# A change to a kernel

A Trainium2 kernel in raw Bass. Each change is traced through the code before it is run; then its result is given, and at the end why.

## The inputs

From the reference program:

~~~python
kernel_name = 'mk_conv_attn_hybrid_d2_conv_nhwc96_34fee0'
~~~

The reference program's inputs, by name, type and shape:

~~~text
x: float32 [8, 56, 56, 96]
L0_conv_ln1_w: float32 [96]
L0_conv_ln1_b: float32 [96]
L0_conv_in_proj_w: float32 [384, 96]
L0_conv_conv_w: float32 [192, 1, 3, 3]
L0_conv_conv_b: float32 [192]
L0_conv_x_proj_w: float32 [4, 38, 192]
L0_conv_dt_proj_w: float32 [4, 192, 6]
L0_conv_dt_proj_b: float32 [4, 192]
L0_conv_A_logs: float32 [768, 16]
L0_conv_Ds: float32 [768]
L0_conv_out_norm_w: float32 [192]
L0_conv_out_norm_b: float32 [192]
L0_conv_out_proj_w: float32 [96, 192]
L0_conv_ln2_w: float32 [96]
L0_conv_ln2_b: float32 [96]
L0_conv_fc1_w: float32 [384, 96]
L0_conv_fc1_b: float32 [384]
L0_conv_fc2_w: float32 [96, 384]
L0_conv_fc2_b: float32 [96]
L1_attn_Wqkv: float32 [96, 288]
L1_attn_bqkv: float32 [288]
L1_attn_Wff: float32 [96, 96]
L1_attn_bff: float32 [96]
L1_ffn_W1: float32 [384, 96]
L1_ffn_b1: float32 [384]
L1_ffn_W2: float32 [96, 384]
L1_ffn_b2: float32 [96]
~~~

## The kernel

This version passes the check below. Parts that the changes do not touch are left out, as marked.

~~~python
from contextlib import ExitStack
import concourse.bass as bass
from concourse import mybir
from concourse.bass import ds
F32 = mybir.dt.float32
BF16 = mybir.dt.bfloat16
F16 = mybir.dt.float16
E5M2 = mybir.dt.float8e5
ALU = mybir.AluOpType
ACT = mybir.ActivationFunctionType
AX_X = mybir.AxisListType.X
C = 96
D = 192
N = 16
K = 4
R = 6
H = W = 56
L = H * W
B = 8
PAIRS = B // 2
HID = 4 * C
TILES = 3
PE_TILES = (0, 2)
TOK = 112
BLK = L // TOK
CH = 4 * TOK
NCH = L // CH
RCH = 7 * W
NRCH = L // RCH
T = 2 * RCH
NT = L // T
STEPS = K * NT
UPS = TILES * N
UB = 4
AHEAD = 4
NB = N // UB
WP = W + 2
PIECES = 2 + TILES
REP = 3 * 2 * N
LOW = REP + 2 * R
LOG_MAX = 64.0
def build(nc, a, out):
    with ExitStack() as ctx:
        def sb(name, shape, dt=F32):
            return ctx.enter_context(nc.sbuf_tensor(name, shape, dt))
        def sem(name):
            return ctx.enter_context(nc.semaphore(name))
        ps = ctx.enter_context(nc.psum_tensor("ps", [128, 8, 512], F32))
        ident = sb("ident", [128, 128])
# ... lines 50 to 59 left out
        chan = sb("chan", [128, TILES, 16])
# ... lines 61 to 83 left out
        xconv = sb("xconv", [128, TILES, L])
        yscan = sb("yscan", [128, TILES, L])
        ARENA = 22850
        arena = sb("arena", [128, ARENA])
        def cut(at, parts, shape, dt=F32):
            n = 1
            for s in shape:
                n *= s
            words = n if dt == F32 else (n + 1) // 2 if dt in (BF16, F16) else (n + 3) // 4
            end = at + words
            assert end <= ARENA, (end, ARENA)
            v = arena[0:parts, at:end]
            if dt != F32:
                v = v.bitcast(dt)[:, 0:n]
            if len(shape) > 1:
                names = "abcd"[:len(shape)]
                v = v.rearrange(f"p ({' '.join(names)}) -> p {' '.join(names)}",
                                **{x: s for x, s in zip(names[1:], shape[1:])})
            return v, end
        xn, at = cut(0, C, [2 * L])
        xt_a = xconv[0:TOK].rearrange("q t l -> q (t l)")[:, 0:2 * BLK * C].rearrange("q (g c) -> q g c", c=C)
        sq_a, at = cut(at, TOK, [2 * BLK, C])
        xpad0, at = cut(at, 128, [H + 2, WP])
        xpad1, at = cut(at, 128, [H + 2, WP])
        xpad = [xpad0, xpad1]
        stat_a, at = cut(at, TOK, [4, 2 * BLK])
        stage_a, at = cut(at, TOK, [2, 4, C])
        dA, at = cut(0, 128, [2, T])
        dBx, at = cut(at, 128, [UB, T])
        hst, at = cut(at, 128, [UB, T])
        prod, at = cut(at, 128, [2, T])
        b_sb, at = cut(at, 128, [2, T])
        dt, at = cut(at, 128, [TILES, T])
        u, at = cut(at, 128, [TILES, T])
        sp_abs, at = cut(at, 128, [T])
        sp_exp, at = cut(at, 128, [T])
        sp_ln, at = cut(at, 128, [T])
        sp_relu, at = cut(at, 128, [T])
        lowrank, at = cut(at, LOW, [T])
        bc, at = cut(at, 96, [2, 2, T], BF16)
        sp_hi, at = cut(at, 96, [T], BF16)
        sp_r1, at = cut(at, 96, [T])
        sp_mid, at = cut(at, 96, [T], BF16)
        xT, at = cut(0, C + 1, [2, L])
        xt, at = cut(at, TOK, [2, BLK, C])
        sq_c0, at = cut(at, 128, [TILES, RCH])
# ... lines 130 to 132 left out
        gate, at = cut(at, 128, [TILES, CH])
        cen, at = cut(at, TOK, [8, C + 1])
        sqt, at = cut(at, TOK, [8, C])
        stat, at = cut(at, TOK, [4, 8])
        lnT, at = cut(at, C + 1, [2, CH])
        gated, _ = cut(at, 128, [TILES, CH])
        hid, at = cut(at, 128, [3, 2, CH])
        y16, at_q = cut(at, 128, [2 * 3, CH], F16)
        xq, at = cut(at_q, C, [2, CH], E5M2)
        hq, at = cut(at, 128, [2 * 3, CH], E5M2)
        o_st, at = cut(at, TOK, [8, C])
        gram_sb, at = cut(gate_at, C + 1, [2, C + 1])
        att1, at = cut(at, C + 1, [2, C])
        att2, at = cut(at, C, [2, C])
        att3 = att1[0:C]
        att_w, at = cut(at, C + 1, [2, C])
        o16, at = cut(at, TOK, [8, C], F16)
        xn_dram = nc.dram_tensor("xn_scratch", [C, 2 * L], F32, kind="Internal").ap()
# ... lines 151 to 155 left out
        ln1_step = sem("ln1_step")
# ... lines 157 to 165 left out
        padded = sem("padded")
        diag_ready = sem("diag_ready")
        conv_ready = sem("conv_ready")
        conv_step = sem("conv_step")
        silu_done = sem("silu_done")
# ... lines 171 to 242 left out
        def open_engine(eng):
            passed[eng.engine] = sem(f"passed_{len(passed)}")
        def apart(eng):
            eng.sem_inc(passed[eng.engine], 1)
        def end_phase(eng, p, i):
            apart(eng)
            eng.drain().then_inc(phase_done, 1)
            eng.wait_ge(phase_done, p * 15 + 5 * (i + 1))
            apart(eng)
        def slot(buf, par, *rest):
            if isinstance(par, int):
                return buf[(slice(None), par, *rest)]
            v = buf[(slice(None), ds(par, 1), *rest)]
            return v.rearrange("p a n -> p (a n)")
        def view(buf, t, k, c):
            at = c if k < 2 else NT - 1 - c
            if k % 2 == 0:
                return buf[:, t, ds(at * T, T)]
            return buf[:, t, :].rearrange("p (h w) -> p w h", w=W)[:, ds(at * (T // H), T // H), :]
        def timed(ap, k):
            if k < 2:
                return ap
            return ap[:, ::-1] if len(ap.shape) == 2 else ap[:, ::-1, ::-1]
        halves_of = (slice(0, 64), slice(64, 128))
        def wide(ap):
            return ap.rearrange("p (w h) -> p w h", h=H)
        def two(bank, n=RCH, parts=128):
            return ps[0:parts, bank:bank + 2, 0:n]
        def halves(ap):
            return ap.rearrange("p (a n) -> p a n", a=2)
        def tokens(bank):
            return ps[0:TOK, bank, 0:4 * C].rearrange("q (n c) -> q n c", n=4)
# ... lines 275 to 297 left out
            def load_tokens(p):
                for s in range(2):
                    sp.dma_start(xt_a[:, s * BLK:(s + 1) * BLK, :],
                                 tok_in[:, ds(p * 2 * BLK + s * BLK, BLK), :]).then_inc(x_loaded[s], 16)
# ... lines 302 to 327 left out
        def _(pool):
            open_engine(pool)
            def rstd(of, into, ready, done, value):
                pool.wait_ge(ready, value)
                apart(pool)
                pool.tensor_tensor(into, of, neg_half[:].to_broadcast([TOK, of.shape[1]]), ALU.pow).then_inc(done, 1)
            pool.wait_ge(rounded, ROUNDED)
            with pool.Fori(0, PAIRS) as p:
# ... lines 336 to 339 left out
                def scaled(k, c, t, group):
                    pool.wait_ge(dt_ready, group + 2)
                    apart(pool)
                    order = wide if k % 2 else (lambda v: v)
                    pool.tensor_tensor(order(timed(u[:, t, :], k)), order(timed(dt[:, t, :], k)),
                                       view(xconv, t, k, c), ALU.mult).then_inc(u_ready, 1)
                def units(base, t, b, prepare=None):
                    for j in range(UB):
                        n = base + b * UB + j
                        pool.wait_ge(b_copied, n + 2)
                        pool.wait_ge(h_ready, n + 1)
                        pool.tensor_tensor(dBx[:, j, :], u[:, t, :], b_sb[:, j % 2, :],
                                           ALU.mult).then_inc(dbx_ready, 1)
                        if prepare and j == 1:
                            prepare()
                def step_body(k, c, nxt):
                    step = p * STEPS + k * NT + c
                    def following():
                        if t < TILES - 1:
                            scaled(k, c, t + 1, step * TILES + t + 1)
                        elif nxt:
                            scaled(*nxt, 0, (step + 1) * TILES)
# ... lines 362 to 383 left out
        def _(act):
# ... lines 385 to 387 left out
            act.activation(negA[:], negA[:], ACT.Exp).then_inc(decay_exp, 1)
            with act.Fori(0, PAIRS) as p:
                for s in range(2):
                    here = slice(s * BLK, (s + 1) * BLK)
                    act.wait_ge(ln1_centred, p * 2 + s + 1)
                    act.activation(sq_a[:, here], xt_a[:, here], ACT.Square).then_inc(ln1_squared, 1)
                with act.Fori(0, NCH) as q:
                    for i in range(2):
                        act.wait_ge(ln1_turned, p * 2 * NCH + q * 2 + (i + 3))
                        apart(act)
                        act.activation(xn[:, ds(q * 2 * CH + i * CH, CH)], ps[0:C, i, 0:CH], ACT.Identity,
                                       bias=cvec[:, 1:2], scale=cvec[:, 0:1]).then_inc(xn_ready, 1)
                for tile in range(2):
                    t = PE_TILES[tile]
                    with act.Fori(0, NRCH // 2) as q:
                        for i in range(2):
                            act.wait_ge(conv_ready, (p * 2 + tile) * NRCH + q * 2 + (i + 1))
                            apart(act)
                            act.activation(xconv[:, t, ds(q * 2 * RCH + i * RCH, RCH)], ps[:, 4 + i, 0:RCH],
                                           ACT.Silu, bias=chan[:, t, 0:1]).then_inc(silu_done, 1)
                    if tile == 0:
                        act.wait_ge(conv_step, p * 9 + 9)
                        apart(act)
                        act.activation(xconv[:, 1], xconv[:, 1], ACT.Silu, bias=chan[:, 1, 0:1])
                end_phase(act, p, 0)
                act.preload_act_table_set("natural_log_exp_and_others")
                def softplus_act(j, k, t, step):
                    group = step * TILES + t
                    bias = dtb[:, k, t:t + 1]
                    if j == 0:
                        act.wait_ge(prep_ready, step * PIECES + t + 3)
                        act.wait_ge(dt_ready, group + 1)
                        act.activation(halves(sp_abs), two(prep_bank), ACT.Abs, bias=bias).then_inc(sp_act, 1)
                        act.activation(halves(sp_relu), two(prep_bank), ACT.Relu, bias=bias).then_inc(prep_free, 1)
                    if j == 1:
                        act.wait_ge(sp_act, group * 4 + 1)
                        act.activation(sp_exp, sp_abs, ACT.Exp, scale=-1.0).then_inc(sp_act, 1)
                    if j == 2:
                        act.wait_ge(sp_act, group * 4 + 2)
                        act.activation(sp_abs, sp_exp, ACT.Copy, bias=1.0).then_inc(sp_act, 1)
                        act.activation(sp_ln, sp_exp, ACT.Ln, bias=1.0).then_inc(sp_act, 1)
                def split_act_part(j, step, which):
                    n = step * 2 + which
                    if j == 0:
                        act.wait_ge(prep_ready, step * PIECES + which + 1)
                        act.wait_ge(split_dve, n * 2 + 1)
                        if which == 0:
                            act.activation(halves(lowrank), two(prep_bank, parts=LOW), ACT.Copy).then_inc(low_ready, 1)
                        act.activation(halves(sp_hi), two(prep_bank, parts=REP), ACT.Copy).then_inc(split_act, 1)
                    if j == UB - 1:
                        act.wait_ge(split_dve, n * 2 + 2)
                        act.activation(sp_mid, sp_r1, ACT.Copy).then_inc(split_act, 1)
                def units(base, k, t, b, prepare=None):
                    for j in range(UB):
                        n = base + b * UB + j
                        act.wait_ge(b_ready, n + 1)
                        act.wait_ge(dbx_ready, n + 1)
                        act.activation(halves(b_sb[:, j % 2, :]), two(b_bank), ACT.Copy).then_inc(b_copied, 1)
                        act.wait_ge(h_ready, n + UB - 1)
                        apart(act)
                        act.activation(dA[:, j % 2, :], dt[:, t, :], ACT.Exp,
                                       scale=negA[:, ds(b * UB + (k * UPS + t * N + j), 1)]).then_inc(dA_ready, 1)
                        if prepare:
                            prepare(j)
                def step_body(k, c, nxt):
                    step = p * STEPS + k * NT + c
                    def early(j):
                        if t == 0:
                            softplus_act(j - 1, k, 1, step)
                        elif nxt and t == 1:
                            split_act_part(j - 1 if j < UB - 1 else j, step + 1, 0)
                        elif nxt:
                            softplus_act(j - 1, nxt[0], 0, step + 1)
                    def late(j):
                        if t == 0:
                            softplus_act(j, k, 2, step)
                        elif nxt and t == 1:
                            split_act_part(j, step + 1, 1)
# ... lines 466 to 483 left out
                with act.Fori(0, NRCH // 2) as q:
# ... lines 485 to 496 left out
                    for i in range(2):
                        act.wait_ge(var_ready, it + (i + 1))
                        act.activation(sq_c[i][:, 0:2], ps[:, 4 * i + 2:4 * i + 4, 0:RCH], ACT.Ln,
                                       bias=eps_col[:, 0:1]).then_inc(ln_taken, 1)
                        for s in range(2):
                            act.activation(sq_c[i][halves_of[s], 2], ps[halves_of[s], 4 * i + 2 + s, 0:RCH], ACT.Ln,
                                           bias=eps_col[halves_of[s], 0:1]).then_inc(ln_taken, 1)
                    for i in range(2):
                        act.wait_ge(ln_taken, (it + (i + 1)) * 3 + 1)
                        act.activation(sq_c[i], sq_c[i], ACT.Exp, scale=-0.5).then_inc(rstd_ready, 1)
                    for i in range(2):
                        act.wait_ge(norm_scaled, it + (i + 3))
                        apart(act)
                        for t in range(TILES):
                            cols = yscan[:, t, ds(q * 2 * RCH + i * RCH, RCH)]
                            act.activation(cols, cols, ACT.Identity, bias=chan[:, t, 3:4],
                                           scale=chan[:, t, 2:3]).then_inc(norm_done, 1)
                def gate_act(it):
                    act.wait_ge(z_ready, it + 1)
                    act.activation(gate, ps[:, 0:3, 0:CH], ACT.Silu).then_inc(gate_ready, 1)
                def mlp_act(q, more):
                    it = p * NCH + q
                    for s in range(2):
                        act.wait_ge(ln2_turned, it * 2 + (s + 1))
                        act.activation(lnT[0:C, s], ps[0:C, 5 + s, 0:CH], ACT.Identity,
                                       bias=cvec[:, 3:4], scale=cvec[:, 2:3]).then_inc(ln2_affine, 1)
                    for s in range(2):
                        act.wait_ge(fc1_ready, it * 2 + (s + 1))
                        for m in range(3):
                            act.activation(hid[:, m, s], ps[:, m + 3 * s, 0:CH], ACT.Gelu_apprx_tanh,
                                           bias=b_f1[:, m:m + 1]).then_inc(gelu_ready, 1)
                    if more:
                        gate_act(it + 1)
# ... lines 530 to 539 left out
                def staged_act(q):
                    it = (p * NCH + q) * 2
                    for s in range(2):
                        act.wait_ge(att_out, it + (s + 1))
                        apart(act)
                        act.activation(lnT[:, s], xT[:, s, ds(q * CH, CH)], ACT.Copy).then_inc(att_staged, 1)
                def quantised_act(q):
                    it = (p * NCH + q) * 2
                    for s in range(2):
                        act.wait_ge(ffn_turned, it + (s + 1))
                        apart(act)
                        act.activation(xq[:, s], ps[0:C, 6 + s, 0:CH], ACT.Copy, saturate=False).then_inc(q_in, 1)
                def ffn_act(q, left):
                    it = (p * NCH + q) * 2
                    for s in range(2):
                        act.wait_ge(q_fc1, it + (s + 1))
                        act.activation(y16[:, 3 * s:3 * s + 3], ps[:, 3 * s:3 * s + 3, 0:CH], ACT.Copy).then_inc(q_fc1_half, 1)
                    if left > 1:
                        staged_act(q + 2)
                    if left:
                        quantised_act(q + 1)
                    for s in range(2):
                        act.wait_ge(q_fc2, it + (s + 1))
                        act.activation(o16[:, 4 * s:4 * s + 4], tokens(3 * s), ACT.Copy).then_inc(q_fc2_half, 1)
# ... lines 564 to 572 left out
        def _(dve):
            open_engine(dve)
            dve.wait_ge(loaded, 16 * len(loads))
            dve.tensor_scalar(negA[:], negA[:], LOG_MAX, None, ALU.min).then_inc(rounded, 1)
            dve.tensor_copy(q_w1[:], staged_w1, saturate=False).then_inc(rounded, 1)
            dve.tensor_copy(q_w2[:], staged_w2, saturate=False).then_inc(rounded, 1)
# ... lines 579 to 584 left out
            dve.memset(neg_half[:], -0.5).then_inc(rounded, 1)
            dve.tensor_reduce(chan[:, :, 1], dsk[:], AX_X, ALU.add).then_inc(rounded, 1)
            dve.wait_ge(rounded, 11)
            dve.tensor_copy(q_b1[:], q_b1r[:]).then_inc(rounded, 1)
            dve.tensor_copy(q_b2[:], q_b2r[:]).then_inc(rounded, 1)
            dve.wait_ge(decay_exp, 1)
            dve.tensor_scalar(negA[:], negA[:], -1.0, None, ALU.mult).then_inc(rounded, 1)
            for counter, ahead in credits:
                dve.sem_inc(counter, ahead)
            with dve.Fori(0, PAIRS) as p:
                images = [slice(s * BLK, (s + 1) * BLK) for s in range(2)]
                step = p * LN1_STEPS
                for s, here in enumerate(images):
                    xx, mean = xt_a[:, here, :], stat_a[:, 0, here]
                    dve.wait_ge(x_loaded[s], p * 16 + 16)
                    dve.tensor_reduce(mean, xx, AX_X, ALU.add).then_inc(ln1_step, 1)
                    dve.wait_ge(ln1_step, step + 2 * s + 1)
                    dve.tensor_scalar(mean, mean, 1.0 / C, None, ALU.mult).then_inc(ln1_step, 1)
                    dve.wait_ge(ln1_step, step + 2 * s + 2)
                    dve.tensor_tensor(xx, xx, mean.unsqueeze(2).to_broadcast([TOK, BLK, C]),
                                      ALU.subtract).then_inc(ln1_centred, 1)
                for t in PE_TILES:
                    for tap in range(9):
                        dve.tensor_scalar(yscan[:, t, tap * 128:(tap + 1) * 128], ident[:],
                                          chan[:, t, 4 + tap:5 + tap], None, ALU.mult).then_inc(diag_ready, 1)
                for s, here in enumerate(images):
                    var = stat_a[:, 1, here]
                    dve.wait_ge(ln1_squared, p * 2 + s + 1)
                    dve.tensor_reduce(var, sq_a[:, here], AX_X, ALU.add).then_inc(ln1_step, 1)
                    dve.wait_ge(ln1_step, step + s + 5)
                    dve.tensor_scalar(var, var, 1.0 / C, 1e-5, ALU.mult, ALU.add).then_inc(ln1_var, 1)
                for n, v in enumerate(xpad):
                    dve.memset(v[:, 0:H + 2:H + 1, :], 0.0).then_inc(ln1_step, 1)
                    dve.wait_ge(ln1_step, step + n + 7)
                    dve.memset(v[:, :, 0:WP:W + 1], 0.0)
                dve.wait_ge(ln1_rstd, p * 2 + 2)
                apart(dve)
                with dve.Fori(0, NCH) as q:
                    for i in range(2):
                        dve.wait_ge(ln1_turned, p * 2 * NCH + q * 2 + (i + 1))
                        dve.tensor_tensor(stage_a[:, i], xt_a[:, ds(q * 8 + i * 4, 4), :],
                                          stat_a[:, 2, ds(q * 8 + i * 4, 4)].unsqueeze(2).to_broadcast([TOK, 4, C]),
                                          ALU.mult).then_inc(ln1_scaled, 1)
                for t in range(TILES):
                    if t == 2:
                        out1 = xconv[:, 1, :].rearrange("p (h w) -> p h w", w=W)
                        dve.wait_ge(padded, (p * TILES + 2) * NRCH + 2)
                        apart(dve)
                        for tap in range(9):
                            dy, dx = divmod(tap, 3)
                            src, weight = xpad1[:, dy:dy + H, dx:dx + W], chan[:, 1, 4 + tap:5 + tap]
                            if tap == 0:
                                dve.tensor_scalar(out1, src, weight, None, ALU.mult).then_inc(conv_step, 1)
                            else:
                                dve.wait_ge(conv_step, p * 9 + tap)
                                dve.scalar_tensor_tensor(out1, src, weight, out1, ALU.mult, ALU.add).then_inc(conv_step, 1)
                        dve.wait_ge(conv_ready, p * 2 * NRCH + NRCH)
                        apart(dve)
                    with dve.Fori(0, NRCH // 2) as q:
                        for i in range(2):
                            dve.wait_ge(inproj_ready, (p * TILES + t) * NRCH + q * 2 + i + 1)
                            apart(dve)
                            dve.tensor_copy(xpad[t % 2][:, ds(q * 14 + i * 7 + 1, 7), 1:1 + W],
                                            ps[:, 2 + i, 0:RCH].rearrange("p (h w) -> p h w", w=W)).then_inc(padded, 1)
                end_phase(dve, p, 0)
                def softplus_dve(j, t, step):
                    group = step * TILES + t
                    if j == 2:
                        dve.wait_ge(sp_act, group * 4 + 4)
                        dve.scalar_tensor_tensor(sp_abs, sp_abs, -1.0, sp_exp, ALU.add, ALU.subtract).then_inc(sp_dve, 1)
                        dve.tensor_tensor(sp_relu, sp_ln, sp_relu, ALU.add).then_inc(sp_dve, 1)
                    if j == 3:
                        dve.wait_ge(sp_dve, group * 2 + 2)
                        dve.tensor_tensor(dt[:, t, :], sp_relu, sp_abs, ALU.subtract).then_inc(dt_ready, 1)
                def split_dve_part(j, par, step, which):
                    n = step * 2 + which
                    if j == 0:
                        dve.wait_ge(split_act, n * 2 + 1)
                        dve.scalar_tensor_tensor(halves(sp_r1), halves(sp_hi), split_mask[:, 0:1],
                                                 two(prep_bank, parts=REP), ALU.mult, ALU.add).then_inc(split_dve, 1)
                    if j == 3:
                        dve.wait_ge(split_act, n * 2 + 2)
                        dve.scalar_tensor_tensor(slot(bc, par, which), sp_mid, split_mask[:, 1:2], sp_r1,
                                                 ALU.mult, ALU.add).then_inc(split_dve, 1)
                def scan(n, j, col):
                    dve.wait_ge(dA_ready, n + 1)
                    dve.wait_ge(dbx_ready, n + 3)
                    dve.wait_ge(prod_ready, n + 1)
                    dve.tensor_tensor_scan(hst[:, j, :], dA[:, j % 2, :], dBx[:, j, :],
                                           carry[:, ds(col, 1)], ALU.mult, ALU.add).then_inc(h_ready, 1)
                def times_c(n, j, col, kept):
                    dve.wait_ge(h_ready, n + 1 + UB)
                    apart(dve)
                    dve.tensor_copy(carry[:, ds(col, 1)], hst[:, j, T - 1:T] if kept else zero_col[:])
                    dve.wait_ge(c_ready, n + 1)
                    dve.wait_ge(prod_used, n + 1)
                    dve.tensor_tensor(halves(prod[:, j % 2, :]), halves(hst[:, j, :]), two(c_bank),
                                      ALU.mult).then_inc(prod_ready, 1)
                def add_y(k, c, t, n):
                    dve.wait_ge(prod_used, n + 2)
# ... lines 685 to 692 left out
                    if k == 0:
                        dve.scalar_tensor_tensor(dst, halves(view(xconv, t, k, c)), chan[:, t, 1:2], src,
                                                 ALU.mult, ALU.add).then_inc(y_added, 1)
                    else:
                        dve.tensor_tensor(dst, dst, src, ALU.add).then_inc(y_added, 1)
                def units(base, col, b, kept, prepare=None):
                    for j in range(UB):
                        if not (isinstance(b, int) and b == 0 and j < 2):
                            scan(base + b * UB + j, j, b * UB + (col + j))
                            times_c(base + b * UB + (j - 1), (j - 1) % UB, b * UB + (col + j - 1), kept)
                        if prepare:
                            prepare(j)
                def step_body(k, c, nxt):
                    step = p * STEPS + k * NT + c
                    def early(j):
                        if t == 0:
                            softplus_dve(j, 1, step)
                        elif nxt and t == 1:
                            split_dve_part(j - 1 if j < UB - 1 else j, (c + 1) % 2, step + 1, 0)
                        elif nxt:
                            softplus_dve(j, 0, step + 1)
                    def late(j):
                        if t == 0:
                            softplus_dve(j, 2, step)
                        elif nxt and t == 1:
                            split_dve_part(j, (c + 1) % 2, step + 1, 1)
# ... lines 719 to 768 left out
                def ln_tokens(steps, done, src, ready, n, gram=None):
                    def four(buf, s):
                        return buf[:, 4 * s:4 * s + 4]
                    def wide_stat(row, s):
                        return four(stat[:, row, :], s).unsqueeze(2).to_broadcast([TOK, 4, C])
# ... lines 774 to 796 left out
                    for s in range(2):
                        dve.wait_ge(ln_rstd, n * 2 + (s + 1))
                        dve.tensor_tensor(four(body, s), four(body, s), wide_stat(2, s), ALU.mult).then_inc(ready, 1)
                dve.memset(xT[C:C + 1, :, :], 1.0).then_inc(ones_set, 1)
                dve.memset(cen[:, :, C:C + 1], 1.0).then_inc(ones_set, 1)
                dve.wait_ge(ones_set, p * 2 + 2)
                dve.wait_ge(c_loaded, p * 32 + 32)
                dve.wait_ge(norm_done, (p * NRCH + NRCH) * TILES)
                apart(dve)
                def gated_dve(q):
                    it = p * NCH + q
                    dve.wait_ge(gate_ready, it + 1)
                    dve.tensor_tensor(gated, gate, yscan[:, :, ds(q * CH, CH)], ALU.mult).then_inc(gated_ready, 1)
                def mlp_dve(q, more):
                    it = p * NCH + q
                    done = it * LN_STEPS
                    def res(s):
                        return xt[:, s, ds(q * 4, 4), :]
                    for s in range(2):
                        dve.wait_ge(outproj_ready, it * 2 + (s + 1))
                        dve.tensor_tensor(res(s), res(s), tokens(3 + s), ALU.add).then_inc(ln_step, 1)
                    ln_tokens(ln_step, done + 2, res, ln2_ready, p * 3 * NCH + q * 2, it * 2)
                    for s in range(2):
                        dve.wait_ge(fc2_ready, it * 2 + (s + 1))
                        dve.tensor_tensor(res(s), res(s), tokens((6, 3)[s]), ALU.add).then_inc(ln_step, 1)
                    for s in range(2):
                        dve.wait_ge(ln_step, done + (s + 13))
                        dve.tensor_tensor(res(s), res(s), b_f2[:].unsqueeze(1).to_broadcast([TOK, 4, C]),
                                          ALU.add).then_inc(ln_step, 1)
                    ln_tokens(ln_step, done + 16, res, tok_ready, p * 3 * NCH + q * 2 + 1)
                    if more:
# ... lines 828 to 832 left out
                def pair_of(bank, parts, n=C, pitch=C):
                    return ps[0:parts, bank, 0:2 * pitch].rearrange("p (s n) -> p s n", s=2)[:, :, 0:n]
# ... lines 835 to 839 left out
                dve.tensor_tensor(att2, pair_of(1, C), hmask[:].unsqueeze(1).to_broadcast([C, 2, C]),
                                  ALU.mult).then_inc(att_dve, 1)
                dve.wait_ge(att_pe, p * 4 + 3)
                dve.tensor_copy(att3, pair_of(2, C)).then_inc(att_dve, 1)
                dve.wait_ge(att_pe, p * 4 + 4)
                dve.tensor_tensor(att_w, pair_of(3, C + 1), b_ff[:].unsqueeze(1).to_broadcast([C + 1, 2, C]),
                                  ALU.add).then_inc(att_dve, 1)
                def attended_dve(q):
                    it = p * NCH + q
                    def res(s):
                        return xt[:, s, ds(q * 4, 4), :]
                    for s in range(2):
                        dve.wait_ge(att_out, it * 2 + (s + 3))
                        dve.tensor_tensor(res(s), res(s), tokens(6 + s), ALU.add).then_inc(att_step, 1)
                    ln_tokens(att_step, it * ATT_STEPS + 2, res, ffn_ready, p * 3 * NCH + 2 * NCH + q)
                def hidden_dve(q):
                    it = p * NCH + q
                    for s in range(2):
                        dve.wait_ge(q_fc1_half, it * 2 + (s + 1))
                        for m in range(3):
                            dve.tensor_scalar(y16[:, m + 3 * s], y16[:, m + 3 * s], q_b1[:, m:m + 1], None,
                                              ALU.add).then_inc(hidden_step, 1)
                    for s in range(2):
                        dve.wait_ge(hidden_step, it * 6 + (3 * s + 3))
                        apart(dve)
                        dve.tensor_scalar(hq[:, 3 * s:3 * s + 3], y16[:, 3 * s:3 * s + 3], 0.0, None, ALU.max,
                                          saturate=False).then_inc(q_hidden, 1)
                def result_dve(q):
                    it = p * NCH + q
                    for s in range(2):
                        here = o16[:, 4 * s:4 * s + 4]
                        dve.wait_ge(q_fc2_half, it * 2 + (s + 3))
                        dve.tensor_tensor(here, here, q_b2[:].unsqueeze(1).to_broadcast([TOK, 4, C]),
                                          ALU.add).then_inc(result_step, 1)
                    dve.wait_ge(stored, it * 32 + 1)
                    for s in range(2):
                        dve.wait_ge(result_step, it * 2 + (1 + s))
                        dve.tensor_tensor(o_st[:, 4 * s:4 * s + 4], xt[:, s, ds(q * 4, 4), :], o16[:, 4 * s:4 * s + 4],
                                          ALU.add).then_inc(result_ready, 1)
                attended_dve(0)
                attended_dve(1)
# ... lines 881 to 890 left out
        def _(pe):
            open_engine(pe)
            pe.wait_ge(loaded, 16 * len(loads))
            pe.wait_ge(rounded, ROUNDED)
            with pe.Fori(0, PAIRS) as p:
                with pe.Fori(0, NCH) as q:
                    for i in range(2):
                        pe.wait_ge(ln1_scaled, p * 2 * NCH + q * 2 + (i + 1))
                        pe.wait_ge(xn_ready, p * 2 * NCH + q * 2 + (i + 1))
                        for j in range(4):
                            mm = pe.transpose(ps[0:C, i, j * TOK:(j + 1) * TOK], stage_a[:, i, j, :],
                                              ident[0:TOK, 0:TOK])
                        mm.then_inc(ln1_turned, 1)
                pe.wait_ge(xn_ready, p * 2 * NCH + 2 * NCH + 2)
                pe.wait_ge(diag_ready, p * 18 + 18)
                apart(pe)
                def in_proj(t):
                    with pe.Fori(0, NRCH // 2) as q:
                        for i in range(2):
                            pe.wait_ge(padded, (p * TILES + t) * NRCH + q * 2 + (i + 1))
                            col = q * 2 * RCH + i * RCH
                            dst = ps[:, 2 + i, 0:RCH]
                            if t < 2:
                                mm = pe.matmul(dst, w_in[:, 0:128], xn[:, ds(col + t * L, RCH)], start=True, stop=True)
                            else:
                                pe.matmul(dst, w_x2[:, 0, :], xn[:, ds(col, RCH)], start=True, stop=False)
                                mm = pe.matmul(dst, w_x2[:, 1, :], xn[:, ds(col + L, RCH)], start=False, stop=True)
                            mm.then_inc(inproj_ready, 1)
                for tile, t in enumerate(PE_TILES):
                    in_proj(t)
                    if t == 0:
                        in_proj(1)
                    pe.wait_ge(padded, (p * TILES + t) * NRCH + NRCH + 2)
                    apart(pe)
                    with pe.Fori(0, NRCH // 2) as q:
                        for i in range(2):
                            pe.wait_ge(silu_done, (p * 2 + tile) * NRCH + q * 2 + (i + 1))
                            for tap in range(9):
                                dy, dx = divmod(tap, 3)
                                mm = pe.matmul(ps[:, 4 + i, 0:RCH].rearrange("p (h w) -> p h w", w=W),
                                               yscan[:, t, tap * 128:(tap + 1) * 128],
                                               xpad[t % 2][:, ds(q * 14 + (i * 7 + dy), 7), dx:dx + W],
                                               start=(tap == 0), stop=(tap == 8))
                            mm.then_inc(conv_ready, 1)
                end_phase(pe, p, 0)
                def xproj(h, k, c, step, which):
                    if h == 0:
                        if which == 0:
                            pe.wait_ge(prep_free, step * TILES + 1)
                        else:
                            pe.wait_ge(split_dve, step * 4 + 2)
                    lo, n = (0, LOW) if which == 0 else (LOW, REP)
                    dst = timed(ps[0:n, prep_bank + (h if k < 2 else 1 - h), 0:RCH], k)
                    for t in range(TILES):
                        mm = pe.matmul(dst, w_xp[:, k, t, lo:lo + n], half_view(k, c, t, h),
                                       start=(t == 0), stop=(t == TILES - 1))
                    if h == 1:
                        mm.then_inc(prep_ready, 1)
                def half_view(k, c, t, h):
                    v = view(xconv, t, k, c)
                    return v[:, h * (T // H // 2):(h + 1) * (T // H // 2), :] if k % 2 else v[:, h * RCH:(h + 1) * RCH]
                def dtproj(h, k, t, step):
                    if h == 0:
                        if t == 0:
                            pe.wait_ge(split_dve, step * 4 + 4)
                        else:
                            pe.wait_ge(prep_free, step * TILES + t + 1)
                        pe.wait_ge(low_ready, step + 1)
                    mm = pe.matmul(ps[:, prep_bank + h, 0:RCH], w_dt[:, k, t, :],
                                   lowrank[:, h * RCH:(h + 1) * RCH], start=True, stop=True)
                    if h == 1:
                        mm.then_inc(prep_ready, 1)
                def spread(n, idx, par, which):
                    bank, done, free = ((b_bank, b_ready, b_copied), (c_bank, c_ready, prod_ready))[which]
                    pe.wait_ge(free, n + (1 if which == 0 else UB))
                    if isinstance(idx, int):
                        pick = sel[:, idx % UPS, :]
                    else:
                        pick = sel[:, ds(idx, 1), :].rearrange("p a c -> p (a c)")
                    for h in range(2):
                        mm = pe.matmul(ps[:, bank + h, 0:RCH], pick,
                                       slot(bc, par, which, slice(h * RCH, (h + 1) * RCH)), start=True, stop=True)
                    mm.then_inc(done, 1)
                def total(n, i):
                    pe.wait_ge(prod_ready, n + 1 + UB)
                    for h in range(2):
                        mm = pe.matmul(ps[:, y_bank + h, 0:RCH], ident[:], prod[:, i, h * RCH:(h + 1) * RCH],
                                       start=False, stop=False, skip_group_check=True)
                    mm.then_inc(prod_used, 1)
                def units(step, base, t, b, par, next_par, prepare=None):
                    for j in range(UB):
                        n = base + b * UB + j
# ... lines 983 to 1001 left out
                    def early(j):
                        h = j - 2
                        if h >= 0 and t == 0:
                            dtproj(h, k, 2, step)
                        elif h >= 0 and nxt and t == 1:
                            xproj(h, *nxt, step + 1, 1)
                    def late(h):
                        if nxt and h < 2:
                            if t == 0:
                                xproj(h, *nxt, step + 1, 0)
                            else:
                                dtproj(h, nxt[0], t - 1, step + 1)
# ... lines 1014 to 1033 left out
                end_phase(pe, p, 1)
                def average(bank, src, done):
                    for s in range(2):
                        pe.matmul(ps[:, bank + s, 0:RCH], avg[:, 0, :], src(s), start=True, stop=False)
                        mm = pe.matmul(ps[:, bank + s, 0:RCH], avg[:, 1 + s, :], src(2), start=False, stop=True)
                    mm.then_inc(done, 1)
# ... lines 1040 to 1048 left out
                def turn(s, bank, done):
                    for n in range(4):
                        mm = pe.transpose(ps[0:C, bank, n * TOK:(n + 1) * TOK], cen[:, 4 * s + n, 0:C], ident[0:TOK, 0:TOK])
                    mm.then_inc(done, 1)
                def to_tokens(bank, operands, done):
                    for j in range(4):
                        ops = operands(slice(j * TOK, (j + 1) * TOK))
                        for i, (lhs, rhs) in enumerate(ops):
                            mm = pe.matmul(ps[0:TOK, bank, j * C:(j + 1) * C], lhs, rhs,
                                           start=(i == 0), stop=(i == len(ops) - 1))
                    mm.then_inc(done, 1)
                pe.wait_ge(c_loaded, p * 32 + 32)
                pe.wait_ge(ln_taken, (p * NRCH + NRCH) * 3 + 1)
                pe.matmul(ps[0:C + 1, 7, 0:256], zerob[:, 0:C + 1], zerob[:, 0:256], start=True, stop=True)
                def z_pe(q):
                    for t in range(2):
                        pe.matmul(ps[:, t, 0:CH], w_in[:, D:D + 128], xT[0:C, t, ds(q * CH, CH)], start=True, stop=True)
                    for s in range(2):
                        mm = pe.matmul(ps[:, 2, 0:CH], w_z2[:, s, :], xT[0:C, s, ds(q * CH, CH)],
                                       start=(s == 0), stop=(s == 1))
                    mm.then_inc(z_ready, 1)
# ... lines 1070 to 1113 left out
                def attended_pe(q):
                    it = p * NCH + q
                    for s in range(2):
                        pe.wait_ge(att_staged, it * 2 + (s + 1))
                        pe.wait_ge(q_in, it * 2 + (s + 1))
                        to_tokens(6 + s, lambda cols: [(lnT[:, s, cols], att_w[:, s, :])], att_out)
                def turned_pe(q):
                    it = p * NCH + q
                    for s in range(2):
                        pe.wait_ge(ffn_ready, it * 2 + (s + 1))
                        turn(s, 6 + s, ffn_turned)
                def ffn_pe(q, more):
                    it = p * NCH + q
                    if more:
                        attended_pe(q + 1)
                    for s in range(2):
                        pe.wait_ge(q_in, it * 2 + (s + 3))
                        pe.wait_ge(q_fc2_half, it * 2 + (s + 1))
                        apart(pe)
                        for m in range(3):
                            mm = pe.matmul(ps[:, m + 3 * s, 0:CH], q_w1[:, m * 128:(m + 1) * 128],
                                           xq[:, s, :], start=True, stop=True)
                        mm.then_inc(q_fc1, 1)
                    if more:
                        turned_pe(q + 1)
                    for s in range(2):
                        pe.wait_ge(q_hidden, it * 2 + (s + 1))
                        apart(pe)
                        to_tokens(3 * s, lambda cols: [(hq[:, m + 3 * s, cols], q_w2[:, m, :]) for m in range(3)], q_fc2)
                attended_pe(0)
                turned_pe(0)
                with pe.Fori(0, NCH - 1) as q:
                    ffn_pe(q, True)
                ffn_pe(NCH - 1, False)
                end_phase(pe, p, 2)
ROUNDED = 14
LN1_STEPS = 8
LN_STEPS = 2 * (1 + 5 + 2 + 5)
ATT_STEPS = 2 * (1 + 5)
def laid_out(x, **w):
    import numpy as np
    g = {k[3:]: np.asarray(v) for k, v in w.items()}
    g = {k.split("_", 1)[1] if k.split("_", 1)[0] in ("conv", "attn", "ffn") else k: v for k, v in g.items()}
    f = np.float32
    def tiles(v):
        return np.stack([v[:128], v[:128], np.concatenate([v[128:], v[128:]])], axis=1)
    def zeros(*s):
        return np.zeros(s, f)
    o = {"x": np.asarray(x)}
# ... lines 1163 to 1199 left out
    chan = zeros(128, TILES, 16)
# ... lines 1201 to 1232 left out
def kernel(**inputs):
    import concourse.bacc as bacc
    from concourse.bass_utils import run_bass_kernel_spmd
    arrays = laid_out(**inputs)
    nc = bacc.Bacc("TRN2", target_bir_lowering=False, num_devices=1)
    aps = {k: nc.dram_tensor(f"in_{k}", v.shape, mybir.dt.from_np(v.dtype), kind="ExternalInput").ap()
           for k, v in arrays.items()}
    out = nc.dram_tensor("out_x", (B, H, W, C), F32, kind="ExternalOutput").ap()
    build(nc, aps, out)
    r = run_bass_kernel_spmd(nc, [{f"in_{k}": v for k, v in arrays.items()}], core_ids=[0])
    return r.results[0]["out_x"]
~~~

## The check

Each version is built for the chip and then run in the instruction-level simulator with its race detector on. The run must end, and the outputs must be finite and agree with the reference within bounds. A version can fail by a data race, a semaphore race, a deadlock, NaN or inf, wrong values, a read of memory that it has not written, or a refusal by the build. The simulator fills memory that was never written with NaN and refuses most reads of bytes that still belong to an earlier tile.

## Change 1, to the kernel above

~~~diff
--- before.py
+++ after.py
@@ -20,7 +20,6 @@
 PAIRS = B // 2
 HID = 4 * C
 TILES = 3
-PE_TILES = (0, 2)
 TOK = 112
 BLK = L // TOK
 CH = 4 * TOK
@@ -103,9 +102,10 @@
         xn, at = cut(0, C, [2 * L])
         xt_a = xconv[0:TOK].rearrange("q t l -> q (t l)")[:, 0:2 * BLK * C].rearrange("q (g c) -> q g c", c=C)
         sq_a, at = cut(at, TOK, [2 * BLK, C])
-        xpad0, at = cut(at, 128, [H + 2, WP])
-        xpad1, at = cut(at, 128, [H + 2, WP])
-        xpad = [xpad0, xpad1]
+        xpad = []
+        for t in range(TILES):
+            v, at = cut(at, 128, [H + 2, WP])
+            xpad.append(v)
         stat_a, at = cut(at, TOK, [4, 2 * BLK])
         stage_a, at = cut(at, TOK, [2, 4, C])
         dA, at = cut(0, 128, [2, T])
@@ -397,18 +397,16 @@
                         apart(act)
                         act.activation(xn[:, ds(q * 2 * CH + i * CH, CH)], ps[0:C, i, 0:CH], ACT.Identity,
                                        bias=cvec[:, 1:2], scale=cvec[:, 0:1]).then_inc(xn_ready, 1)
-                for tile in range(2):
-                    t = PE_TILES[tile]
-                    with act.Fori(0, NRCH // 2) as q:
-                        for i in range(2):
-                            act.wait_ge(conv_ready, (p * 2 + tile) * NRCH + q * 2 + (i + 1))
-                            apart(act)
-                            act.activation(xconv[:, t, ds(q * 2 * RCH + i * RCH, RCH)], ps[:, 4 + i, 0:RCH],
-                                           ACT.Silu, bias=chan[:, t, 0:1]).then_inc(silu_done, 1)
-                    if tile == 0:
-                        act.wait_ge(conv_step, p * 9 + 9)
+                with act.Fori(0, NRCH // 2) as q:
+                    for i in range(2):
+                        act.wait_ge(conv_ready, p * NRCH + q * 2 + (i + 1))
                         apart(act)
-                        act.activation(xconv[:, 1], xconv[:, 1], ACT.Silu, bias=chan[:, 1, 0:1])
+                        act.activation(xconv[:, 0, ds(q * 2 * RCH + i * RCH, RCH)], ps[:, 4 + i, 0:RCH],
+                                       ACT.Silu, bias=chan[:, 0, 0:1]).then_inc(silu_done, 1)
+                for t in range(1, TILES):
+                    act.wait_ge(conv_step, (p * 2 + t) * 9)
+                    apart(act)
+                    act.activation(xconv[:, t], xconv[:, t], ACT.Silu, bias=chan[:, t, 0:1])
                 end_phase(act, p, 0)
                 act.preload_act_table_set("natural_log_exp_and_others")
                 def softplus_act(j, k, t, step):
@@ -603,10 +601,9 @@
                     dve.wait_ge(ln1_step, step + 2 * s + 2)
                     dve.tensor_tensor(xx, xx, mean.unsqueeze(2).to_broadcast([TOK, BLK, C]),
                                       ALU.subtract).then_inc(ln1_centred, 1)
-                for t in PE_TILES:
-                    for tap in range(9):
-                        dve.tensor_scalar(yscan[:, t, tap * 128:(tap + 1) * 128], ident[:],
-                                          chan[:, t, 4 + tap:5 + tap], None, ALU.mult).then_inc(diag_ready, 1)
+                for tap in range(9):
+                    dve.tensor_scalar(yscan[:, 0, tap * 128:(tap + 1) * 128], ident[:],
+                                      chan[:, 0, 4 + tap:5 + tap], None, ALU.mult).then_inc(diag_ready, 1)
                 for s, here in enumerate(images):
                     var = stat_a[:, 1, here]
                     dve.wait_ge(ln1_squared, p * 2 + s + 1)
@@ -626,26 +623,24 @@
                                           stat_a[:, 2, ds(q * 8 + i * 4, 4)].unsqueeze(2).to_broadcast([TOK, 4, C]),
                                           ALU.mult).then_inc(ln1_scaled, 1)
                 for t in range(TILES):
-                    if t == 2:
-                        out1 = xconv[:, 1, :].rearrange("p (h w) -> p h w", w=W)
-                        dve.wait_ge(padded, (p * TILES + 2) * NRCH + 2)
-                        apart(dve)
-                        for tap in range(9):
-                            dy, dx = divmod(tap, 3)
-                            src, weight = xpad1[:, dy:dy + H, dx:dx + W], chan[:, 1, 4 + tap:5 + tap]
-                            if tap == 0:
-                                dve.tensor_scalar(out1, src, weight, None, ALU.mult).then_inc(conv_step, 1)
-                            else:
-                                dve.wait_ge(conv_step, p * 9 + tap)
-                                dve.scalar_tensor_tensor(out1, src, weight, out1, ALU.mult, ALU.add).then_inc(conv_step, 1)
-                        dve.wait_ge(conv_ready, p * 2 * NRCH + NRCH)
-                        apart(dve)
                     with dve.Fori(0, NRCH // 2) as q:
                         for i in range(2):
                             dve.wait_ge(inproj_ready, (p * TILES + t) * NRCH + q * 2 + i + 1)
                             apart(dve)
-                            dve.tensor_copy(xpad[t % 2][:, ds(q * 14 + i * 7 + 1, 7), 1:1 + W],
+                            dve.tensor_copy(xpad[t][:, ds(q * 14 + i * 7 + 1, 7), 1:1 + W],
                                             ps[:, 2 + i, 0:RCH].rearrange("p (h w) -> p h w", w=W)).then_inc(padded, 1)
+                dve.wait_ge(padded, (p * TILES + TILES) * NRCH + 2)
+                apart(dve)
+                for t in range(1, TILES):
+                    conv = xconv[:, t, :].rearrange("p (h w) -> p h w", w=W)
+                    for tap in range(9):
+                        dy, dx = divmod(tap, 3)
+                        src, weight = xpad[t][:, dy:dy + H, dx:dx + W], chan[:, t, 4 + tap:5 + tap]
+                        if tap == 0:
+                            dve.tensor_scalar(conv, src, weight, None, ALU.mult).then_inc(conv_step, 1)
+                        else:
+                            dve.wait_ge(conv_step, (p * 2 + (t - 1)) * 9 + tap)
+                            dve.scalar_tensor_tensor(conv, src, weight, conv, ALU.mult, ALU.add).then_inc(conv_step, 1)
                 end_phase(dve, p, 0)
                 def softplus_dve(j, t, step):
                     group = step * TILES + t
@@ -902,7 +897,7 @@
                                               ident[0:TOK, 0:TOK])
                         mm.then_inc(ln1_turned, 1)
                 pe.wait_ge(xn_ready, p * 2 * NCH + 2 * NCH + 2)
-                pe.wait_ge(diag_ready, p * 18 + 18)
+                pe.wait_ge(diag_ready, p * 9 + 9)
                 apart(pe)
                 def in_proj(t):
                     with pe.Fori(0, NRCH // 2) as q:
@@ -916,22 +911,19 @@
                                 pe.matmul(dst, w_x2[:, 0, :], xn[:, ds(col, RCH)], start=True, stop=False)
                                 mm = pe.matmul(dst, w_x2[:, 1, :], xn[:, ds(col + L, RCH)], start=False, stop=True)
                             mm.then_inc(inproj_ready, 1)
-                for tile, t in enumerate(PE_TILES):
+                for t in range(TILES):
                     in_proj(t)
-                    if t == 0:
-                        in_proj(1)
-                    pe.wait_ge(padded, (p * TILES + t) * NRCH + NRCH + 2)
-                    apart(pe)
-                    with pe.Fori(0, NRCH // 2) as q:
-                        for i in range(2):
-                            pe.wait_ge(silu_done, (p * 2 + tile) * NRCH + q * 2 + (i + 1))
-                            for tap in range(9):
-                                dy, dx = divmod(tap, 3)
-                                mm = pe.matmul(ps[:, 4 + i, 0:RCH].rearrange("p (h w) -> p h w", w=W),
-                                               yscan[:, t, tap * 128:(tap + 1) * 128],
-                                               xpad[t % 2][:, ds(q * 14 + (i * 7 + dy), 7), dx:dx + W],
-                                               start=(tap == 0), stop=(tap == 8))
-                            mm.then_inc(conv_ready, 1)
+                with pe.Fori(0, NRCH // 2) as q:
+                    for i in range(2):
+                        pe.wait_ge(silu_done, p * NRCH + q * 2 + (i + 1))
+                        pe.wait_ge(padded, (p * TILES + 1) * NRCH + 2)
+                        for tap in range(9):
+                            dy, dx = divmod(tap, 3)
+                            mm = pe.matmul(ps[:, 4 + i, 0:RCH].rearrange("p (h w) -> p h w", w=W),
+                                           yscan[:, 0, tap * 128:(tap + 1) * 128],
+                                           xpad[0][:, ds(q * 14 + (i * 7 + dy), 7), dx:dx + W],
+                                           start=(tap == 0), stop=(tap == 8))
+                        mm.then_inc(conv_ready, 1)
                 end_phase(pe, p, 0)
                 def xproj(h, k, c, step, which):
                     if h == 0:
~~~

### Trace

1. Hunks in order.
 - Constants: `PE_TILES` is removed.
 - Arena: `xpad` becomes three planes of `[H + 2, WP]` in place of two; `stat_a` and `stage_a` move up.
 - ACT: a PE convolution drain for tile 0 only (banks 4 and 5, `conv_ready`, `silu_done`), then whole-tile Silu on tiles 1 and 2 behind `conv_step`.
 - DVE diagonals: nine into `yscan[:, 0]` instead of eighteen, on `diag_ready`.
 - DVE in-projection copies go to `xpad[t]`; nine-tap convolutions of tiles 1 and 2 follow, on `conv_step`.
 - PE: the `diag_ready` wait becomes `p * 9 + 9`; three `in_proj` calls, then one convolution loop on tile 0.
 - Not in any hunk: the border memset loop `for n, v in enumerate(xpad)`, which now runs three times, and `LN1_STEPS = 8`.

2. Is there space? `BLK` is 28 and `L` is 3136. In words: `xn` 6272; `sq_a` 56*96 = 5376, end 11648; three planes of 58*58 = 3364 add 10092, end 21740; `stat_a` 4*56 = 224, end 21964; `stage_a` 2*4*96 = 768, end 22732. `ARENA` is 22850, so `assert end <= ARENA` holds with 118 words (472 bytes) over. Later phases start their cuts at 0 again, or at `at` values that no longer chain from this block: `dA, at = cut(0, ...)`. They do not move.

3. Are diagonals and their wait consistent? `diag_ready` receives 9 per pair and PE waits for `p * 9 + 9`: 9, 18, 27, 36 at p = 0 to 3. PE reads only `yscan[:, 0, ...]`, the tile written. Closed.

4. Is `padded` counted right? `NRCH` is 8, so 24 copies come per pair. `in_proj` waits for `(p*3+t)*8 + q*2 + i + 1` with a buffer depth of two, while the first DVE copy waits for the projection; two credits must therefore precede, as the `+ 2` in the other waits reflects (the credit list is left out). At p = 0 PE's convolution waits for 1*8 + 2 = 10, which is the eighth copy, the end of tile 0. DVE waits for 26, the 24th copy, before its taps; at p = 3 it waits for 12*8 + 2 = 98. Each wait names the last copy that its reader needs, so both readers see complete interiors.

5. Does the PE convolution deadlock with the DVE? PE issues all three `in_proj` calls first; DVE serves 24 copies without waiting on the convolution. PE then waits for `silu_done >= p*8 + q*2 + i + 1`, with two credits for banks 4 and 5; ACT gives eight per pair. At q = 0, i = 0 the value needed is 1; at q = 3, i = 1 it is 8, and by then six drains plus two credits have arrived. ACT waits for `conv_ready >= p*8 + q*2 + i + 1`, eight per pair. No cycle appears. Banks 2 and 3 belong to the projection and banks 4 and 5 to the convolution, so these do not meet.

6. Do the DVE taps order themselves? Per pair `conv_step` gains 18. At p = 0, t = 1 the waits are 1 to 8; at t = 2 they are 9 + tap, thus 10 to 17, each being the preceding tap's increment. ACT waits for `(p*2 + t)*9`: 9 and 18 at p = 0, 27 and 36 at p = 1. Each is the ninth tap of its tile. Both SBUF tensor inputs start at partition 0.

7. Does writing `xconv[:, 1]` or `[:, 2]` strike `xt_a`? `xt_a` covers words 0 to 5375 of `xconv`, which is tile 0 and part of tile 1. Its last readers are DVE's `ln1_scaled` products; PE transposes wait for those, ACT's `xn` follows the transposes, the projections wait for `xn_ready`, and the taps wait for the copies of the projections. The overlap is ordered.

8. How many `ln1_step` increments does a pair now make? Per image there are two from the mean (reduce and scale), so 4; the variance reduces give 2, making 6; the memset loop gives `dve.memset(v[:, 0:H + 2:H + 1, :], 0.0).then_inc(ln1_step, 1)` once per plane, now 3. The total is 9. The base is `step = p * LN1_STEPS` with `LN1_STEPS = 8`, which was 4 + 2 + 2.

9. Pair p = 0: the base is 0. Mean waits are 1, 2, 3, 4; variance waits are 5, 6; memset waits are `step + n + 7` = 7, 8, 9. Every one matches its own producer. The semaphore ends at 9.

10. Pair p = 1: the base is 8 and the semaphore already holds 9. For s = 0, `tensor_reduce(mean, xx, AX_X, ALU.add)` is issued, then `dve.wait_ge(ln1_step, step + 2 * s + 1)` asks for 9. It is met before the reduce completes. `tensor_scalar(mean, mean, 1.0 / C, ...)` then reads and rewrites `stat_a[:, 0, here]` with nothing ordering it after the reduce. The next wait asks for 10, which the reduce alone reaches, so the subtraction can read `mean` before the scale has landed.

11. Could the same queue order these? The Trainium skill's Vector engine page states that the drain after each operation does not make a same-engine read-after-write safe; it measured stale reads of a reduced statistic used next as a per-partition scalar operand. Nothing printed between the two instructions supplies another wait: `x_loaded[s]` stands before the reduce and concerns the DMA. No `end_phase` drain lies between these two.

12. Does the surplus heal? All `ln1_step` increments shown come from DVE and no printed line clears the semaphore; a multiplying base in p also implies accumulation. At p = 2 the surplus is 2 and at p = 3 it is 3. The variance waits (`step + s + 5`) and memset waits are early as well. Waits being met early causes no hang. A single engine makes these increments, so the wait is not contested by different engines; the fault is the unordered memory access.

13. Weighing: space, `diag_ready`, `padded`, `conv_ready`, `silu_done` and `conv_step` all balance. The third plane adds a ninth `ln1_step` increment per pair against a base of eight. The forecast is a data race on the mean row of `stat_a` at the start of the second pair, between the DVE reduce and the scale; wrong values could follow only as a later symptom. Parts left out (the credit list, `laid_out`) do not bear on this count.

Verdict before the run: it fails with a data race (chance of passing: 4 in 100).

### Result

The version failed with a data race.

~~~text
RaceCondition: Single-core race (core 0)
READ(arena) without proper synchronization with prior op WRITE(arena) which is DVE instruction #3133, but this READ is only synchronized with DVE instructions through #3132.
Prior Instruction I-6857 : DVE TensorReduce wait:S[x_loaded0]>=R[DVE_tmp_6854] out=[dt.float32@arena_set+21740:[[22850, 112], [1, 28]]] in=[dt.float32@xconv_set:[[9408, 112], [96, 28], [1, 96]]] op=AluOpType.add axis=AxisListType.X  update:S[ln1_step]++1
Current Instruction I-6863 : DVE TensorScalarPtr wait:S[ln1_step]>=R[DVE_tmp_6860] out=[dt.float32@arena_set+21740:[[22850, 112], [1, 28]]] in=[dt.float32@arena_set+21740:[[22850, 112], [1, 28]], 0.010416666666666666] op0=AluOpType.mult reverse0=False op1=AluOpType.bypass reverse1=False apply_transpose=False is_tensor_scalar_addr=False is_scalar_tensor_tensor=False is_tensor_tensor_scan=False negate_second_output=False  update:S[ln1_step]++1
~~~

## Trying a fix

Steps 8 to 10 found this. I-6857 is the reduce, DVE #3133, writing `stat_a` at arena+21740; I-6863 is the scale, ordered only through #3132. `LN1_STEPS` must count the third plane's increment, so it becomes 9. The constant mends every `step` wait at once.

~~~diff
--- before.py
+++ after.py
@@ -1140,5 +1140,5 @@
                 end_phase(pe, p, 2)
 ROUNDED = 14
-LN1_STEPS = 8
+LN1_STEPS = 9
 LN_STEPS = 2 * (1 + 5 + 2 + 5)
 ATT_STEPS = 2 * (1 + 5)
~~~

With base 9p, the mean waits are 1 to 4, the variance waits 5 and 6, and the memset waits 7 to 9 above the base, each equal to its producer's increment in all four pairs. No space or other count changes. The remaining risk is the third plane and moved `stat_a` meeting a last output store of the previous pair in `o_st`; phase B likely already needs that store finished, so a pass is expected. Chance of passing: 86 in 100.

The patched version passed the check.

The run confirms that a base growing by 9 orders the accesses that change 1 left unordered; the patched version was not run on a chip. The patch cures the fault and gives up neither an overlap nor a part of the change. The forecast's remark that phase B "likely already needs that store finished" is a guess at left-out lines. The pass shows only that the simulator found no such race.

## Why change 1 failed

The deciding rule is that DVE queue order and the drain after each operation do not by themselves make a same-engine read after write safe, as the Trainium skill's Vector engine page states of that drain. It measured stale reads of a reduced statistic used as the next operation's scalar operand, and of the tail of a tile copied right after it was written. Here the mean row is read as a tensor input right after the reduce writes it, so harm on a chip is likely, but it was not run there. Before the change, two planes made 4 + 2 + 2 = 8, equal to the base.

The trace in hindsight. Step 8 decided it by counting increments per pair against the constant, and step 10 ran the count to the pair of instructions reported. The arena end 22732 with 118 words over, the `padded` waits 10, 26 and 98, and the `conv_step` waits 9, 18, 27 and 36 all hold when recounted. The two credits in steps 4 and 5 rest on a left-out list; the pass of the patched version supports them in the simulator only. The early subtraction wait in step 10 is the same fault, gone in the patched version.

To carry over. When a list whose loop increments a semaphore changes length, recount the increments per outer trip against the constant that scales the wait base, and test the second trip as well, since the first can still match.
